# A change to a kernel

A Trainium2 kernel in raw Bass. Each change is traced through the code before it is run; then its result is given, and at the end why.

## The inputs

From the reference program:

~~~python
kernel_name = 'mk_adaln_ffn_d1_seqx_r4_045ed9'
_drawn_inputs = setup_inputs
def setup_inputs(seed: int=0):
    np.random.seed(seed)
    _w = jnp.asarray
    def _rec_inputs():
        import jax
        import jax.numpy as jnp
        _rk = jax.random.key(seed)
        x = -1.394e-06 + 0.9999 * jax.random.normal(jax.random.fold_in(_rk, 1), (64, 64, 512), jnp.float32)
        _lenS = 64 - jax.random.randint(jax.random.fold_in(_rk, 7), (64,), 0, max(1, 64 // 4) + 1, jnp.int32)
        _lenS2 = 64 - jax.random.randint(jax.random.fold_in(_rk, 8), (64,), 0, max(1, 64 // 4) + 1, jnp.int32)
        cond_2048 = -0.00499425 + 1.0058 * jax.random.normal(jax.random.fold_in(_rk, 11), (64, 512), jnp.float32)
        return (x, cond_2048)
    x, cond_2048 = _rec_inputs()
    def _L0_cond_setup():
        import jax, jax.numpy as jnp
        import numpy as np
        B, T, D = (16, 128, 512)
        key = jax.random.key(seed)
        k0, k1, k2, k3 = jax.random.split(key, 4)
        scale = 1.0 / np.sqrt(D)
        return {'initial_state': jax.random.normal(k0, (B, D), jnp.float32), 'inputs': jax.random.normal(k1, (B, T, D), jnp.float32), 'W_ih': jax.random.normal(k2, (D, 3 * D), jnp.float32) * scale, 'W_hh': jax.random.normal(k3, (D, 3 * D), jnp.float32) * scale, 'b_ih': jnp.zeros((3 * D,), jnp.float32), 'b_hh': jnp.zeros((3 * D,), jnp.float32)}
    _L0_cond_all = _L0_cond_setup()
    _L0_cond_in = {k: v for k, v in _L0_cond_all.items() if k in ('W_ih', 'W_hh', 'b_ih', 'b_hh')}
    del _L0_cond_all
    def _L0_ffn_setup():
        import jax, jax.numpy as jnp
        import numpy as np
        EPS = 1e-07
        def per_token_quant_int8(x, eps=EPS):
            absmax = jnp.max(jnp.abs(x), axis=-1, keepdims=True)
            scale = jnp.maximum(absmax, eps) / 127.0
            q = jnp.clip(jnp.round(x / scale), -128, 127).astype(jnp.int8)
            return (q, scale)
        key = jax.random.key(seed)
        k1, k2, k3, k4 = jax.random.split(key, 4)
        B, S, IN, OUT = (4, 1024, 512, 512)
        x = jax.random.normal(k1, (B, S, IN), dtype=jnp.float32)
        weight = jax.random.randint(k2, (OUT, IN), -127, 128, dtype=jnp.int32).astype(jnp.int8)
        w_scale = jax.random.uniform(k3, (OUT, 1), dtype=jnp.float32) * 0.01 + 0.0001
        bias = jax.random.normal(k4, (OUT,), dtype=jnp.float32)
        return {'x': x, 'weight': weight, 'w_scale': w_scale, 'bias': bias}
    _L0_ffn_all = _L0_ffn_setup()
    _L0_ffn_in = {k: v for k, v in _L0_ffn_all.items() if k in ('weight', 'w_scale', 'bias')}
    del _L0_ffn_all
    return {'x': x, 'cond_2048': cond_2048, 'L0_cond_W_ih': _L0_cond_in['W_ih'], 'L0_cond_W_hh': _L0_cond_in['W_hh'], 'L0_cond_b_ih': _L0_cond_in['b_ih'], 'L0_cond_b_hh': _L0_cond_in['b_hh'], 'L0_ffn_weight': _L0_ffn_in['weight'], 'L0_ffn_w_scale': _L0_ffn_in['w_scale'], 'L0_ffn_bias': _L0_ffn_in['bias']}
def setup_inputs(seed=0):
    import zlib
    import numpy as np
    out = dict(_drawn_inputs(seed))
    spreads = {'L0_cond_b_ih': (0.0, 0.1), 'L0_cond_b_hh': (0.0, 0.1)}
    factors = {}
    for name, (base, spread) in spreads.items():
        noise = np.random.default_rng([zlib.crc32(name.encode()), seed]).standard_normal(out[name].shape)
        drawn = base * np.exp(spread * noise) if base else spread * noise
        out[name] = jnp.asarray(drawn.astype(out[name].dtype))
    for name, factor in factors.items():
        out[name] = (out[name] * factor).astype(out[name].dtype)
    return out
~~~

## The kernel

This version passes the check below. Parts that the changes do not touch are left out, as marked.

~~~python
from contextlib import ExitStack
import concourse.bass as bass
from concourse import mybir
def gru_int8_kernel(nc, x_cols, x, cond, W_ih, W_hh, b_ih, b_hh, weight_t, w_scale, ffn_bias, out):
    F32, F32R = mybir.dt.float32, mybir.dt.float32r
    BF16, F16 = mybir.dt.bfloat16, mybir.dt.float16
    I8, I32 = mybir.dt.int8, mybir.dt.int32
    ALU, ACT = mybir.AluOpType, mybir.ActivationFunctionType
    AXIS_X = mybir.AxisListType.X
    B, T, D = x.shape
    P = 128
    K = D // P
    HALF = D // 2
    G = 3 * D
    RZ = 2 * HALF
    PAIRS = T // 2
    BODY = 4
    TRIPS = T // BODY
    FILL = 2
    RING = BODY
    N0 = 2 * RZ
    EPS, QMAX = 1e-7, 127.0
    MAGIC = 1.5 * 2.0 ** 23
    ctx = ExitStack()
    with ctx:
        def sb(name, shape, dt=F32):
            return ctx.enter_context(nc.sbuf_tensor(name, shape, dt))
        def bank(name):
            return ctx.enter_context(nc.psum_tensor(name, [P, 512], F32))
        def sem(name):
            return ctx.enter_context(nc.semaphore(name))
# ... lines 32 to 36 left out
        ffn_w = sb("ffn_w", [P, K, D], BF16)
# ... lines 38 to 40 left out
        warm = sb("warm", [P, 4 * P], BF16)
        wscale_row = sb("wscale_row", [P, D])
        fbias_row = sb("fbias_row", [P, D])
        ident = sb("ident", [P, P])
# ... lines 45 to 50 left out
        hT = sb("hT", [P, RING, K, B])
        rz = sb("rz", [P, RZ])
        omz = sb("omz", [P, HALF])
        zh = sb("zh", [P, HALF])
        absmax = sb("absmax", [P, 1])
        absmax_other = sb("absmax_other", [P, 1])
        scale = sb("scale", [P, 2, 1])
        inv = sb("inv", [P, 1])
        inv_wide = sb("inv_wide", [P, P])
        scaled = sb("scaled", [P, K, P])
        rounded = sb("rounded", [P, K, P])
        q = sb("q", [P, K, P], BF16)
        acc_scaled = sb("acc_scaled", [P, D])
# ... lines 64 to 71 stand in the diff
        def gi_bank(p, i):
            if isinstance(p, int) and p == 1 and i < 2:
                return (ps_ffn, ps_tok)[i]
            return ps_gi[i]
        gate = ps_n[:, HALF:]
        wih_loaded = [sem(f"wih_loaded{piece}") for piece in range(3 * K)]
        whh_rz_loaded = [sem(f"whh_rz_loaded{k}") for k in range(K)]
        whh_n_loaded = [sem(f"whh_n_loaded{k}") for k in range(K)]
        biases_loaded, h0_loaded = sem("biases_loaded"), sem("h0_loaded")
        ffn_consts_loaded, w8_loaded = sem("ffn_consts_loaded"), sem("w8_loaded")
        zeroed, ident_ready = sem("zeroed"), sem("ident_ready")
        warm_ready, x0_lo_ready = sem("warm_ready"), sem("x0_lo_ready")
# ... lines 84 to 87 left out
        gi_done = [sem(f"gi_done{i}") for i in range(3)]
        gi_used = [sem(f"gi_used{i}") for i in range(3)]
        rz_done, n_done = sem("rz_done"), sem("n_done")
        rz_pre_ready, rz_ready = sem("rz_pre_ready"), sem("rz_ready")
        hn_b_ready, r_hn_ready = sem("hn_b_ready"), sem("r_hn_ready")
        n_pre_ready, n_ready = sem("n_pre_ready"), sem("n_ready")
        omz_ready, zh_ready = sem("omz_ready"), sem("zh_ready")
        omz_n_ready, h_ready = sem("omz_n_ready"), sem("h_ready")
        hT_done, hT_ready = sem("hT_done"), sem("hT_ready")
        absmax_ready, absmax_other_ready = sem("absmax_ready"), sem("absmax_other_ready")
        scale_ready, inv_ready, inv_wide_ready = sem("scale_ready"), sem("inv_ready"), sem("inv_wide_ready")
# ... lines 99 to 106 stand in the diff
            if not (isinstance(count, int) and count <= 0):
# ... lines 108 to 123 stand in the diff
            if is_pair(p):
                eng.wait_ge(acc_scaled_ready, p + 1)
                wait(eng, y_ready, p)
                eng.tensor_tensor(ffn16[:], acc_scaled[:], fbias_row[:], ALU.add).then_inc(ffn16_ready, 1)
                eng.wait_ge(ffn16_ready, p + 1)
                eng.wait_ge(x_tok_loaded[s], 16 * (p - s) + 32)
                wait(eng, y_stored[s], 16 * (p - s))
                eng.tensor_tensor(y_tok[:, s], x_tok[:, s], ffn16[:], ALU.add).then_inc(y_ready, 1)
        block = ctx.enter_context(nc.Block())
        @block.sync
        def _(sp):
# ... lines 135 to 144 left out
            def load_x_tok(p, s):
                if is_pair(p):
                    wait(sp, y_ready, p - 1)
                    for t2 in range(2):
                        sp.dma_start(x_tok[t2 * B:(t2 + 1) * B, s], x_steps[bass.ds(2 * p + t2, 1)]
                                     ).then_inc(x_tok_loaded[s], 16)
            def store_y(p, s):
                if is_pair(p):
                    sp.wait_ge(y_ready, p + 1)
                    for t2 in range(2):
                        sp.dma_start(out_steps[bass.ds(2 * p + t2, 1)], y_tok[t2 * B:(t2 + 1) * B, s]
                                     ).then_inc(y_stored[s], 16)
            load_x(0, 0)
            for piece in range(1, 3 * K):
                k, cols = piece // 3, slice((piece % 3) * RZ, (piece % 3 + 1) * RZ)
# ... lines 160 to 165 left out
            for vec, tile in ((b_ih, bias_rzn), (b_hh, bias_hh)):
                gates = vec.rearrange("(a g h c) -> h a g c", a=1, g=3, h=2)
                for half in range(2):
                    sp.dma_start(tile[half * B:(half + 1) * B].rearrange("p (g c) -> p g c", g=3),
                                 gates[half].broadcast_to([B, 3, HALF])).then_inc(biases_loaded, 16)
            for j in range(2):
                for k in (j, 2 + j):
                    sp.dma_start(whh[:, k, 0:N0], W_hh[k * P:(k + 1) * P, 0:N0]).then_inc(whh_rz_loaded[k], 16)
            for j in range(2):
                for k in (j, 2 + j):
                    sp.dma_start(whh[:, k, N0:], W_hh[k * P:(k + 1) * P, N0:]).then_inc(whh_n_loaded[k], 16)
            load_x(2, 0)
            sp.dma_start(ffn_w8[:], weight_t.rearrange("(k p) n -> p k n", p=P)).then_inc(w8_loaded, 16)
            sp.dma_start(wscale_row[:], w_scale.rearrange("n a -> a n").broadcast_to([P, D])
                         ).then_inc(ffn_consts_loaded, 16)
# ... lines 181 to 186 stand in the diff
                        load_x(pair + 2, s)
# ... lines 188 to 203 stand in the diff
            pool.wait_ge(zeroed, 1)
            pool.affine_select(out=ident[:], in_=ident[:], compare_op=ALU.not_equal, fill=1.0, base=0,
                               pattern=[[-1, P]], channel_multiplier=1).then_inc(ident_ready, 1)
            def split_x_lo(p, s):
                if is_pair(p):
                    wait(pool, gi_done[2], p - 1)
                    pool.wait_ge(x_hi_ready, p + 1)
                    pool.tensor_tensor(x_lo[:, s], x_raw[:, s], x_hi[:, s].bitcast(F32), ALU.subtract
# ... lines 212 to 218 left out
            def body(trip):
                for s in range(BODY):
                    t = BODY * trip + s
                    pair, ps = 2 * trip + s // 2, s // 2
                    wait(pool, h_ready, t)
                    pool.wait_ge(rz_ready, t + 1)
                    pool.tensor_tensor(zh[:], rz[:, HALF:RZ], h[:, s % 2], ALU.mult).then_inc(zh_ready, 1)
                    pool.tensor_scalar(omz[:], rz[:, HALF:RZ], -1.0, 1.0, ALU.mult, ALU.add
                                       ).then_inc(omz_ready, 1)
                    if s % 2 == 0:
                        split_x_lo(pair + 2, ps)
# ... lines 230 to 236 stand in the diff
                if is_pair(p):
# ... lines 238 to 243 stand in the diff
                               ).then_inc(hT_ready, 1)
            act.dma_start(wih[:, 0, 0:RZ], W_ih[0:P, 0:RZ]).then_inc(wih_loaded[0], 16)
            split_x_hi(0, 0)
            for piece in range(3 * K):
                k, cols = piece // 3, slice((piece % 3) * RZ, (piece % 3 + 1) * RZ)
                act.wait_ge(wih_loaded[piece], 16)
                act.activation(wih_hi[:, k, cols], wih[:, k, cols], ACT.Copy).then_inc(wih_hi_ready, 1)
# ... lines 251 to 253 left out
            def body(trip):
                for s in range(BODY):
                    t = BODY * trip + s
                    pair = 2 * trip + s // 2
                    act.wait_ge(rz_pre_ready, t + 1)
# ... lines 259 to 266 stand in the diff
                    if s % 2 == 0 and not (isinstance(t, int) and t == 0):
                        split_x_hi(pair + 2, s // 2)
            steps(act, body)
        @block.vector
        def _(dve):
            dve.memset(warm[:], 1.0).then_inc(warm_ready, 1)
            dve.memset(ones[:], 1.0)
            dve.wait_ge(x_hi_ready, 1)
            dve.tensor_tensor(x_lo[:, 0], x_raw[:, 0], x_hi[:, 0].bitcast(F32), ALU.subtract
                              ).then_inc(x0_lo_ready, 1)
            for piece in range(3 * K):
                k, cols = piece // 3, slice((piece % 3) * RZ, (piece % 3 + 1) * RZ)
                dve.wait_ge(wih_hi_ready, piece + 1)
                dve.tensor_tensor(wih_lo[:, k, cols], wih[:, k, cols], wih_hi[:, k, cols].bitcast(F32), ALU.subtract
                                  ).then_inc(wih_lo_ready, 1)
            dve.wait_ge(biases_ready, 1)
            def take_gi(p, ps, i):
                if not is_pair(p):
                    return
                dve.wait_ge(gi_done[i], p + 1)
                for t2 in range(2):
                    tok = slice(t2 * B, (t2 + 1) * B)
                    for half in ((i,) if i < 2 else (0, 1)):
                        rows = slice(half * B, (half + 1) * B)
                        cols = slice(0, RZ) if i < 2 else slice(RZ, 3 * HALF)
                        src = gi_bank(p, i)[tok, 0:RZ] if i < 2 else gi_bank(p, i)[tok, half * HALF:(half + 1) * HALF]
                        last = dve.tensor_tensor(gi[rows, ps, t2, cols], src, bias_rzn[rows, cols], ALU.add)
                last.then_inc(gi_used[i], 1)
            def row_max(u, buf, t2, ps):
                if not isinstance(u, int) or u >= 0:
                    own, other = slice(t2 * B, (t2 + 1) * B), slice((1 - t2) * B, (2 - t2) * B)
                    dve.wait_ge(h_ready, u + 1)
                    dve.tensor_reduce(absmax[:], h[:, buf], AXIS_X, ALU.max, apply_absolute_value=True
                                      ).then_inc(absmax_ready, 1)
                    dve.wait_ge(absmax_ready, u + 1)
                    dve.tensor_scalar(absmax_other[own], absmax[other], EPS, None, ALU.max
                                      ).then_inc(absmax_other_ready, 1)
                    dve.wait_ge(absmax_other_ready, u + 1)
                    dve.tensor_scalar(scale[own, ps], absmax[own], absmax_other[own], 1.0 / QMAX, ALU.max, ALU.mult
                                      ).then_inc(scale_ready, 1)
            def invert(p, ps, rows, u, nth):
                if is_pair(p):
                    dve.wait_ge(scale_ready, u + 1)
                    dve.reciprocal(inv[rows], scale[rows, ps]).then_inc(inv_ready, 1)
                    dve.wait_ge(inv_ready, nth + 1)
# ... lines 312 to 333 stand in the diff
                    dve.wait_ge(inv_cols_done, p + 1)
                    wait(dve, rounded_ready, p)
                    for t2 in range(2):
                        tok = slice(t2 * B, (t2 + 1) * B)
                        last = dve.tensor_tensor(scaled[:, :, tok], hT[:, slots[t2]],
                                                 ps_tok[:, tok].rearrange("p (a b) -> p a b", a=1
                                                                          ).broadcast_to([P, K, B]), ALU.mult)
                    last.then_inc(scaled_ready, 1)
                    dve.wait_ge(scaled_ready, p + 1)
                    dve.tensor_scalar(rounded[:], scaled[:], MAGIC, MAGIC + 127.0, ALU.add, ALU.min
                                      ).then_inc(rounded_ready, 1)
                    dve.wait_ge(rounded_ready, p + 1)
                    wait(dve, ffn_done, p)
                    dve.tensor_scalar(q[:], rounded[:], MAGIC - 128.0, MAGIC, ALU.max, ALU.subtract
                                      ).then_inc(q_ready, 1)
            def scale_acc(p, ps):
                if is_pair(p):
                    dve.wait_ge(ffn_done, p + 1)
                    wait(dve, ffn16_ready, p)
                    dve.scalar_tensor_tensor(acc_scaled[:], ps_ffn[:], scale[:, ps], wscale_row[:],
                                             ALU.mult, ALU.mult).then_inc(acc_scaled_ready, 1)
            for i in (2, 0, 1):
                take_gi(0, 0, i)
            def body(trip):
# ... lines 358 to 378 stand in the diff
                    dve.wait_ge(hn_b_ready, t + 1)
                    dve.wait_ge(rz_ready, t + 1)
                    dve.tensor_tensor(gate, gate, rz[:, 0:HALF], ALU.mult).then_inc(r_hn_ready, 1)
                    dve.wait_ge(r_hn_ready, t + 1)
                    dve.wait_ge(gi_used[2], pair + 1)
                    dve.tensor_tensor(gate, gate, gi[:, ps, t2, RZ:], ALU.add
# ... lines 385 to 392 stand in the diff
                    dve.wait_ge(omz_n_ready, t + 1)
                    dve.wait_ge(zh_ready, t + 1)
                    dve.tensor_tensor(h[:, (s + 1) % 2], gate, zh[:], ALU.add).then_inc(h_ready, 1)
                    if isinstance(t, int) and t == 0:
                        dve.wait_ge(w8_loaded, 16)
                        dve.tensor_copy(ffn_w[:].rearrange("p k n -> p (k n)"),
# ... lines 399 to 422 stand in the diff
            def gi_matmuls(p, ps, i, k_range):
                if not is_pair(p):
                    return
                if k_range[0] == 0:
                    if gi_bank(p, i) is ps_gi[i]:
                        wait(pe, gi_used[i], p)
                    pe.wait_ge(x_lo_ready, p)
                cols = slice(i * RZ, (i + 1) * RZ)
                for k in k_range:
                    for part, (xs, ws) in enumerate(PARTS):
                        last = pe.matmul(gi_bank(p, i)[:], xs[:, ps, k], ws[:, k, cols],
                                         start=(k == 0 and part == 0), stop=(k == K - 1 and part == 2))
                if k_range[-1] == K - 1:
                    last.then_inc(gi_done[i], 1)
            def transpose_h(t_next, buf):
                for j in range(2):
                    last = pe.transpose(ps_hT[:, j * P:(j + 1) * P], h[:, buf, j * P:(j + 1) * P], ident[:])
                last.then_inc(hT_done, 1)
            chunks = [(j, half, 2 * half + j) for j in range(2) for half in range(2)]
            def h_products(slot, first):
                for i, (j, kh, k) in enumerate(chunks):
                    if first:
                        pe.wait_ge(whh_rz_loaded[k], 16)
                    for half in range(2):
                        last = pe.matmul(ps_rz[half * B:(half + 1) * B, :], hT[:, slot, 2 * j + kh],
                                         whh[:, k, half * RZ:(half + 1) * RZ], start=(i == 0), stop=(i == K - 1))
                last.then_inc(rz_done, 1)
                for i, (j, kh, k) in enumerate(chunks):
                    if first:
                        pe.wait_ge(whh_n_loaded[k], 16)
                    for half in range(2):
                        last = pe.matmul(ps_n[half * B:(half + 1) * B, 0:HALF], hT[:, slot, 2 * j + kh],
                                         whh[:, k, N0 + half * HALF:N0 + (half + 1) * HALF],
                                         start=(i == 0), stop=(i == K - 1))
                last.then_inc(n_done, 1)
            def transpose_inv(p, nth, cols):
                if is_pair(p):
                    pe.wait_ge(inv_wide_ready, nth + 1)
                    pe.transpose(cols[:, 0:P], inv_wide[:], ident[:]).then_inc(inv_cols_done, 1)
            def ffn_products(p):
                if is_pair(p):
                    pe.wait_ge(q_ready, p + 1)
                    wait(pe, acc_scaled_ready, p)
# ... lines 466 to 471 stand in the diff
                last = pe.matmul(ps_gi[i][:], xs[:, 0, k], ws[:, k, i * RZ:(i + 1) * RZ],
                                 start=(k == 0 and part == 0), stop=(k == K - 1 and part == 2))
                if k == K - 1 and part == 2:
                    last.then_inc(gi_done[i], 1)
            pe.wait_ge(warm_ready, 1)
            for _ in range(WARM):
                pe.matmul(ps_ffn[:], warm[:, 0:P], warm[:], start=True, stop=True)
# ... lines 479 to 494 left out
            gi_matmuls(1, 1, 2, range(1))
            def body(trip):
                for s in range(BODY):
                    t = BODY * trip + s
                    pair, ps, t2 = 2 * trip + s // 2, s // 2, s % 2
                    pe.wait_ge(hT_ready, t + 1)
                    h_products(s, isinstance(t, int) and t == 0)
                    if isinstance(t, int) and t == 0:
                        gi_matmuls(1, 1, 2, range(1, K))
                        gi_matmuls(2, 0, 0, range(1))
# ... lines 505 to 540 stand in the diff
    import concourse.bacc as bacc
    from concourse.bass_utils import run_bass_kernel_spmd
    b, t, d = x.shape
    x_cols = np.ascontiguousarray(
        np.asarray(x).reshape(b, t // 2, 2, d // 128, 128).transpose(1, 4, 3, 2, 0)).reshape(t // 2, 128, -1)
    weight_t = np.ascontiguousarray(np.asarray(L0_ffn_weight).T).view(np.int32)
# ... lines 547 to 563 left out
~~~

## The check

Each version is built for the chip and then run in the instruction-level simulator with its race detector on. The run must end, and the outputs must be finite and agree with the reference within bounds. A version can fail by a data race, a semaphore race, a deadlock, NaN or inf, wrong values, a read of memory that it has not written, or a refusal by the build. The simulator fills memory that was never written with NaN and refuses most reads of bytes that still belong to an earlier tile.

## Change 1, to the kernel above

~~~diff
--- before.py
+++ after.py
@@ -64,8 +64,20 @@
         ffn16 = sb("ffn16", [P, D], F16)
         x_tok = sb("x_tok", [P, 2, D])
         y_tok = sb("y_tok", [P, 2, D])
-        tail_acc = sb("tail_acc", [P, D])
-        tail_ffn16 = sb("tail_ffn16", [P, D], F16)
+        wscale_half = sb("wscale_half", [P, HALF])
+        fbias_half = sb("fbias_half", [P, HALF])
+        tail_x = sb("tail_x", [P, 2, HALF])
+        tail_y = sb("tail_y", [P, 2, HALF])
+        tail_absmax = sb("tail_absmax", [P, 2, 1])
+        tail_other = sb("tail_other", [P, 2, 1])
+        tail_scale = sb("tail_scale", [P, 2, 1])
+        tail_inv = sb("tail_inv", [P, 2, 1])
+        tail_clipped = sb("tail_clipped", [P, HALF])
+        tail_rounded = sb("tail_rounded", [P, 2, HALF])
+        tail_qT = sb("tail_qT", [P, 2, 2, P], BF16)
+        tail_acc = sb("tail_acc", [P, HALF])
+        tail_scaled = sb("tail_scaled", [P, HALF])
+        tail_ffn16 = sb("tail_ffn16", [P, 2, HALF], F16)
         ps_rz, ps_n, ps_hT = bank("ps_rz"), bank("ps_n"), bank("ps_hT")
         ps_gi = [bank("ps_gi_rz0"), bank("ps_gi_rz1"), bank("ps_gi_n")]
         ps_tok, ps_ffn = bank("ps_tok"), bank("ps_ffn")
@@ -99,8 +111,16 @@
         inv_cols_done, scaled_ready = sem("inv_cols_done"), sem("scaled_ready")
         rounded_ready, q_ready, ffn_done = sem("rounded_ready"), sem("q_ready"), sem("ffn_done")
         acc_scaled_ready, ffn16_ready, y_ready = sem("acc_scaled_ready"), sem("ffn16_ready"), sem("y_ready")
-        tail_acc_ready, tail_ffn16_ready, tail_y_ready = sem("tail_acc_ready"), sem("tail_ffn16_ready"), sem("tail_y_ready")
-        tail_ffn_done = [sem("tail_ffn_done0"), sem("tail_ffn_done1")]
+        halves_loaded, tail_x_loaded = sem("halves_loaded"), sem("tail_x_loaded")
+        tail_absmax_ready, tail_other_ready = sem("tail_absmax_ready"), sem("tail_other_ready")
+        tail_scale_ready, tail_inv_ready = sem("tail_scale_ready"), sem("tail_inv_ready")
+        tail_clipped_ready, tail_rounded_ready = sem("tail_clipped_ready"), sem("tail_rounded_ready")
+        tail_qT_done, tail_qT_ready, tail_ffn_done = sem("tail_qT_done"), sem("tail_qT_ready"), sem("tail_ffn_done")
+        tail_acc_ready, tail_scaled_ready = sem("tail_acc_ready"), sem("tail_scaled_ready")
+        tail_x1_ready, last_acc_ready, last_ffn16_ready = sem("tail_x1_ready"), sem("last_acc_ready"), sem("last_ffn16_ready")
+        tail0_ffn16_ready, tail0_y_ready = sem("tail0_ffn16_ready"), sem("tail0_y_ready")
+        tail1_acc_ready, tail1_ffn16_ready, tail1_y_ready = sem("tail1_acc_ready"), sem("tail1_ffn16_ready"), sem("tail1_y_ready")
+        last_y_ready, tail_stored = sem("last_y_ready"), sem("tail_stored")
         x_tok_loaded = [sem("x_tok_loaded0"), sem("x_tok_loaded1")]
         y_stored = [sem("y_stored0"), sem("y_stored1")]
         def wait(eng, semaphore, count):
@@ -108,16 +128,18 @@
                 eng.wait_ge(semaphore, count)
         LAST = PAIRS - 1
         WARM = 9
-        def is_last(trip):
-            return isinstance(trip, int) and trip == TRIPS - 1
+        def is_step(t, which):
+            return isinstance(t, int) and t == which
+        HEADS = [slice(0, B), slice(B, P)]
         def is_pair(p):
             return not isinstance(p, int) or 0 <= p < PAIRS
         def steps(eng, body):
             for trip in range(FILL):
                 body(trip)
-            with eng.Fori(FILL, TRIPS - 1) as trip:
+            with eng.Fori(FILL, TRIPS - 2) as trip:
                 body(trip)
-            body(TRIPS - 1)
+            for trip in range(TRIPS - 2, TRIPS):
+                body(trip)
         x_steps = x.rearrange("b t d -> t b d")
         out_steps = out.rearrange("b t d -> t b d")
         def finish_y(eng, p, s):
@@ -181,6 +203,16 @@
             sp.dma_start(fbias_row[:], ffn_bias.rearrange("(a n) -> a n", a=1).broadcast_to([P, D])
                          ).then_inc(ffn_consts_loaded, 16)
             def body(trip):
+                if isinstance(trip, int) and trip == 1:
+                    for half, rows in enumerate(HEADS):
+                        cols = slice(half * HALF, (half + 1) * HALF)
+                        sp.dma_start(wscale_half[rows], w_scale[cols].rearrange("n a -> a n").broadcast_to([B, HALF])
+                                     ).then_inc(halves_loaded, 16)
+                        sp.dma_start(fbias_half[rows], ffn_bias[cols].rearrange("(a n) -> a n", a=1
+                                                                                ).broadcast_to([B, HALF])
+                                     ).then_inc(halves_loaded, 16)
+                        for i in range(2):
+                            sp.dma_start(tail_x[rows, i], x_steps[T - 2 + i, :, cols]).then_inc(tail_x_loaded, 16)
                 for s in range(2):
                     pair = 2 * trip + s
                     if not (isinstance(trip, int) and pair == 0):
@@ -188,16 +220,16 @@
                     load_x_tok(pair - 1, 1 - s)
                     store_y(pair - 2, s)
             steps(sp, body)
-            load_x_tok(LAST, 1)
-            store_y(LAST - 1, 0)
-            for side in range(2):
-                cols = slice(side * HALF, (side + 1) * HALF)
-                sp.wait_ge(tail_y_ready, side + 1)
-                for t2 in range(2):
-                    sp.dma_start(out_steps[T - 2 + t2, :, cols], y_tok[t2 * B:(t2 + 1) * B, 1, cols]
-                                 ).then_inc(y_stored[1], 16)
-            sp.wait_ge(y_stored[0], 32 * (PAIRS // 2))
-            sp.wait_ge(y_stored[1], 32 * (PAIRS // 2) + 32)
+            for i, semaphore in enumerate((tail0_y_ready, tail1_y_ready)):
+                sp.wait_ge(semaphore, 1)
+                for half in ((0, 1) if i == 0 else (0,)):
+                    sp.dma_start(out_steps[T - 2 + i, :, half * HALF:(half + 1) * HALF], tail_y[HEADS[half], i]
+                                 ).then_inc(tail_stored, 16)
+            sp.wait_ge(last_y_ready, 1)
+            sp.dma_start(out_steps[T - 4], y_tok[0:B, 0]).then_inc(tail_stored, 16)
+            sp.wait_ge(y_stored[0], 32 * (PAIRS // 2 - 1))
+            sp.wait_ge(y_stored[1], 32 * (PAIRS // 2 - 1))
+            sp.wait_ge(tail_stored, 16 * 6)
         @block.gpsimd
         def _(pool):
             pool.memset(ident[:], 0.0).then_inc(zeroed, 1)
@@ -230,7 +262,18 @@
                     else:
                         finish_y(pool, pair - 2, ps)
             steps(pool, body)
-            finish_y(pool, LAST - 1, 0)
+            pool.wait_ge(halves_loaded, 64)
+            pool.wait_ge(tail_x_loaded, 64)
+            pool.wait_ge(tail_acc_ready, 1)
+            pool.tensor_tensor(tail_scaled[:], tail_acc[:], wscale_half[:], ALU.mult).then_inc(tail_scaled_ready, 1)
+            pool.wait_ge(tail_scaled_ready, 1)
+            pool.tensor_tensor(tail_ffn16[:, 0], tail_scaled[:], fbias_half[:], ALU.add).then_inc(tail0_ffn16_ready, 1)
+            pool.wait_ge(tail0_ffn16_ready, 1)
+            pool.tensor_tensor(tail_y[:, 0], tail_x[:, 0], tail_ffn16[:, 0], ALU.add).then_inc(tail0_y_ready, 1)
+            pool.wait_ge(last_ffn16_ready, 1)
+            pool.wait_ge(x_tok_loaded[0], 16 * (LAST - 1) + 32)
+            pool.wait_ge(y_stored[0], 16 * (LAST - 1))
+            pool.tensor_tensor(y_tok[:, 0], x_tok[:, 0], ffn16[:], ALU.add).then_inc(last_y_ready, 1)
         @block.scalar
         def _(act):
             def split_x_hi(p, s):
@@ -238,6 +281,10 @@
                     wait(act, gi_done[2], p - 1)
                     act.wait_ge(x_loaded[s], 8 * (p - s) + 16)
                     act.activation(x_hi[:, s], x_raw[:, s], ACT.Copy).then_inc(x_hi_ready, 1)
+            def copy_qT(i, bank_):
+                act.wait_ge(tail_qT_done, i + 1)
+                act.activation(tail_qT[:, i].rearrange("p j n -> p (j n)"), bank_[:, 0:HALF], ACT.Copy, bias=-MAGIC
+                               ).then_inc(tail_qT_ready, 1)
             def copy_hT(t_next, slot):
                 act.wait_ge(hT_done, t_next + 1)
                 act.activation(hT[:, slot].rearrange("p k b -> p (k b)"), ps_hT[:, 0:2 * P], ACT.Copy
@@ -259,8 +306,23 @@
                     act.activation(rz[:], ps_rz[:], ACT.Sigmoid).then_inc(rz_ready, 1)
                     if isinstance(t, int) and t == 0:
                         split_x_hi(2, 0)
+                    if is_step(t, T - 1):
+                        copy_qT(0, ps_gi[1])
                     act.wait_ge(n_pre_ready, t + 1)
                     act.activation(gate, gate, ACT.Tanh).then_inc(n_ready, 1)
+                    if is_step(t, T - 1):
+                        act.wait_ge(tail_ffn_done, 1)
+                        act.activation(tail_acc[:], ps_gi[2][:, 0:HALF], ACT.Copy, scale=tail_scale[:, 0]
+                                       ).then_inc(tail_acc_ready, 1)
+                        act.wait_ge(tail_x_loaded, 64)
+                        act.wait_ge(scaled_ready, LAST)
+                        act.activation(ps_tok[:, HALF:], tail_x[:, 1], ACT.Copy).then_inc(tail_x1_ready, 1)
+                        copy_qT(1, ps_hT)
+                        act.wait_ge(tail1_y_ready, 1)
+                        act.dma_start(out_steps[T - 1, :, HALF:], tail_y[HEADS[1], 1]).then_inc(tail_stored, 16)
+                        act.wait_ge(last_y_ready, 1)
+                        act.dma_start(out_steps[T - 3], y_tok[B:P, 0]).then_inc(tail_stored, 16)
+                        continue
                     if s % 2 == 0:
                         wait(act, scaled_ready, pair - 1)
                     copy_hT(t + 1, (s + 1) % RING)
@@ -312,22 +374,29 @@
                     wait(dve, inv_cols_done, nth)
                     dve.tensor_scalar(inv_wide[rows], ones[rows], inv[rows], None, ALU.mult
                                       ).then_inc(inv_wide_ready, 1)
-            def quantize_last(t2, nth, cols, slot):
-                tok = slice(t2 * B, (t2 + 1) * B)
-                dve.wait_ge(inv_cols_done, nth + 1)
-                if t2 == 1:
-                    dve.wait_ge(hT_ready, T + 1)
-                dve.wait_ge(rounded_ready, nth)
-                dve.tensor_tensor(scaled[:, :, tok], hT[:, slot],
-                                  cols[:, tok].rearrange("p (a b) -> p a b", a=1).broadcast_to([P, K, B]), ALU.mult
-                                  ).then_inc(scaled_ready, 1)
-                dve.wait_ge(scaled_ready, nth + 1)
-                dve.tensor_scalar(rounded[:, :, tok], scaled[:, :, tok], MAGIC, MAGIC + 127.0, ALU.add, ALU.min
-                                  ).then_inc(rounded_ready, 1)
-                dve.wait_ge(rounded_ready, nth + 1)
-                dve.wait_ge(ffn_done, LAST)
-                dve.tensor_scalar(q[:, :, tok], rounded[:, :, tok], MAGIC - 128.0, MAGIC, ALU.max, ALU.subtract
-                                  ).then_inc(q_ready, 1)
+            def tail_step(i):
+                buf = (T - 1 + i) % 2
+                dve.wait_ge(h_ready, T - 1 + i)
+                dve.tensor_reduce(tail_absmax[:, i], h[:, buf], AXIS_X, ALU.max, apply_absolute_value=True
+                                  ).then_inc(tail_absmax_ready, 1)
+                dve.wait_ge(tail_absmax_ready, i + 1)
+                for own in range(2):
+                    dve.tensor_scalar(tail_other[HEADS[own], i], tail_absmax[HEADS[1 - own], i], EPS, None, ALU.max
+                                      ).then_inc(tail_other_ready, 1)
+                dve.wait_ge(tail_other_ready, 2 * i + 2)
+                dve.tensor_scalar(tail_scale[:, i], tail_absmax[:, i], tail_other[:, i], 1.0 / QMAX, ALU.max, ALU.mult
+                                  ).then_inc(tail_scale_ready, 1)
+                dve.wait_ge(tail_scale_ready, i + 1)
+                dve.reciprocal(tail_inv[:, i], tail_scale[:, i]).then_inc(tail_inv_ready, 1)
+                dve.wait_ge(tail_inv_ready, i + 1)
+                clipped = tail_clipped[:] if i == 0 else ps_rz[:, HALF:]
+                if i == 1:
+                    dve.wait_ge(rz_ready, T)
+                dve.tensor_scalar(clipped, h[:, buf], tail_inv[:, i], 127.0, ALU.mult, ALU.min
+                                  ).then_inc(tail_clipped_ready, 1)
+                dve.wait_ge(tail_clipped_ready, i + 1)
+                dve.tensor_scalar(tail_rounded[:, i], clipped, -128.0, MAGIC, ALU.max, ALU.add
+                                  ).then_inc(tail_rounded_ready, 1)
             def quantize(p, ps):
                 if is_pair(p):
                     slots = (1, 2) if ps == 0 else (3, 0)
@@ -358,21 +427,37 @@
                 for s in range(BODY):
                     t = BODY * trip + s
                     pair, ps, t2 = 2 * trip + s // 2, s // 2, s % 2
-                    if t2 == 0:
+                    if is_step(t, T - 5):
+                        take_gi(LAST - 1, 0, 1)
+                        scale_acc(LAST - 4, 1)
+                    elif is_step(t, T - 4):
+                        take_gi(LAST - 1, 0, 2)
+                        quantize(LAST - 3, 0)
+                    elif is_step(t, T - 3):
+                        take_gi(LAST, 1, 0)
+                        scale_acc(LAST - 3, 0)
+                    elif is_step(t, T - 2):
+                        take_gi(LAST, 1, 1)
+                        take_gi(LAST, 1, 2)
+                        quantize(LAST - 2, 1)
+                    elif is_step(t, T - 1):
+                        quantize(LAST - 1, 0)
+                        scale_acc(LAST - 2, 1)
+                        tail_step(0)
+                    elif t2 == 0:
                         take_gi(pair + 1, 1 - ps, 0)
                         quantize(pair - 2, ps)
                     else:
                         take_gi(pair + 1, 1 - ps, 1)
                         take_gi(pair + 1, 1 - ps, 2)
                         scale_acc(pair - 2, ps)
-                        if is_last(trip) and s == BODY - 1:
-                            quantize(LAST - 1, 0)
                     dve.wait_ge(rz_done, t + 1)
                     dve.wait_ge(gi_used[0], pair + 1)
                     dve.wait_ge(gi_used[1], pair + 1)
                     dve.tensor_tensor(ps_rz[:], ps_rz[:], gi[:, ps, t2, 0:RZ], ALU.add
                                       ).then_inc(rz_pre_ready, 1)
-                    row_max(t - 1, s % 2, 1 - t2, 1 - ps if t2 == 0 else ps)
+                    if not is_step(t, T - 1):
+                        row_max(t - 1, s % 2, 1 - t2, 1 - ps if t2 == 0 else ps)
                     dve.wait_ge(n_done, t + 1)
                     dve.tensor_tensor(gate, ps_n[:, 0:HALF], bias_hn[:], ALU.add
                                       ).then_inc(hn_b_ready, 1)
@@ -385,8 +470,6 @@
                                       ).then_inc(n_pre_ready, 1)
                     if t2 == 0:
                         invert(pair - 1, 1 - ps, slice(0, P), t - 1, pair - 1)
-                    elif is_last(trip) and s == BODY - 1:
-                        invert(LAST, 1, slice(0, B), T - 2, LAST)
                     dve.wait_ge(n_ready, t + 1)
                     dve.wait_ge(omz_ready, t + 1)
                     dve.tensor_tensor(gate, gate, omz[:], ALU.mult).then_inc(omz_n_ready, 1)
@@ -399,24 +482,22 @@
                                         ffn_w8[:].rearrange("p k n -> p (k n)").bitcast(I8)).then_inc(ffn_w_ready, 1)
                         dve.wait_ge(ffn_consts_loaded, 32)
             steps(dve, body)
-            row_max(T - 1, 0, 1, 1)
-            invert(LAST, 1, slice(B, P), T - 1, LAST + 1)
-            quantize_last(0, LAST, ps_tok, 3)
-            quantize_last(1, LAST + 1, ps_gi[0], 0)
-            scale_acc(LAST - 1, 0)
-            dve.wait_ge(x_tok_loaded[1], 16 * (LAST - 1) + 32)
-            dve.wait_ge(y_stored[1], 16 * (LAST - 1))
-            for side, acc in enumerate((ps_rz, ps_n)):
-                cols = slice(side * HALF, (side + 1) * HALF)
-                dve.wait_ge(tail_ffn_done[side], 1)
-                dve.scalar_tensor_tensor(tail_acc[:, cols], acc[:, 0:HALF], scale[:, 1], wscale_row[:, cols],
-                                         ALU.mult, ALU.mult).then_inc(tail_acc_ready, 1)
-                dve.wait_ge(tail_acc_ready, side + 1)
-                dve.tensor_tensor(tail_ffn16[:, cols], tail_acc[:, cols], fbias_row[:, cols], ALU.add
-                                  ).then_inc(tail_ffn16_ready, 1)
-                dve.wait_ge(tail_ffn16_ready, side + 1)
-                dve.tensor_tensor(y_tok[:, 1, cols], x_tok[:, 1, cols], tail_ffn16[:, cols], ALU.add
-                                  ).then_inc(tail_y_ready, 1)
+            tail_step(1)
+            dve.wait_ge(ffn_done, LAST)
+            dve.wait_ge(y_ready, LAST - 1)
+            dve.scalar_tensor_tensor(ps_ffn[:], ps_ffn[:], scale[:, 0], wscale_row[:], ALU.mult, ALU.mult
+                                     ).then_inc(last_acc_ready, 1)
+            dve.wait_ge(last_acc_ready, 1)
+            dve.tensor_tensor(ffn16[:], ps_ffn[:], fbias_row[:], ALU.add).then_inc(last_ffn16_ready, 1)
+            dve.wait_ge(halves_loaded, 64)
+            dve.wait_ge(tail_ffn_done, 2)
+            dve.scalar_tensor_tensor(ps_rz[:, 0:HALF], ps_rz[:, 0:HALF], tail_scale[:, 1], wscale_half[:],
+                                     ALU.mult, ALU.mult).then_inc(tail1_acc_ready, 1)
+            dve.wait_ge(tail1_acc_ready, 1)
+            dve.tensor_tensor(tail_ffn16[:, 1], ps_rz[:, 0:HALF], fbias_half[:], ALU.add).then_inc(tail1_ffn16_ready, 1)
+            dve.wait_ge(tail1_ffn16_ready, 1)
+            dve.wait_ge(tail_x1_ready, 1)
+            dve.tensor_tensor(tail_y[:, 1], ps_tok[:, HALF:], tail_ffn16[:, 1], ALU.add).then_inc(tail1_y_ready, 1)
         @block.tensor
         def _(pe):
             PARTS = ((x_hi, wih_hi), (x_lo, wih_hi), (x_hi, wih_lo))
@@ -466,6 +547,67 @@
                     for i, (j, kh, k) in enumerate(chunks):
                         last = pe.matmul(ps_ffn[:], q[:, 2 * j + kh], ffn_w[:, k], start=(i == 0), stop=(i == K - 1))
                     last.then_inc(ffn_done, 1)
+            def keep_clock(n):
+                for _ in range(n):
+                    pe.matmul(ps_gi[0][:], warm[:, 0:P], warm[:], start=True, stop=True)
+            def transpose_tail_q(i, bank_):
+                pe.wait_ge(tail_rounded_ready, i + 1)
+                for j in range(2):
+                    last = pe.transpose(bank_[:, j * P:(j + 1) * P], tail_rounded[:, i, j * P:(j + 1) * P], ident[:])
+                last.then_inc(tail_qT_done, 1)
+            def tail_products(i, bank_):
+                pe.wait_ge(tail_qT_ready, i + 1)
+                for n, (j, kh, k) in enumerate(chunks):
+                    for half in range(2):
+                        last = pe.matmul(bank_[half * B:(half + 1) * B, 0:HALF], tail_qT[:, i, j, kh * B:(kh + 1) * B],
+                                         ffn_w[:, k, half * HALF:(half + 1) * HALF], start=(n == 0), stop=(n == K - 1))
+                last.then_inc(tail_ffn_done, 1)
+            def late_fill(t):
+                if t == T - 7:
+                    transpose_inv(LAST - 4, LAST - 4, ps_tok)
+                    gi_matmuls(LAST - 1, 0, 0, range(K))
+                elif t == T - 6:
+                    gi_matmuls(LAST - 1, 0, 1, range(1, K))
+                    ffn_products(LAST - 4)
+                    gi_matmuls(LAST - 1, 0, 2, range(1))
+                elif t == T - 5:
+                    transpose_inv(LAST - 3, LAST - 3, ps_tok)
+                    gi_matmuls(LAST - 1, 0, 2, range(2, K))
+                    gi_matmuls(LAST, 1, 0, range(2))
+                elif t == T - 4:
+                    gi_matmuls(LAST, 1, 0, range(3, K))
+                    ffn_products(LAST - 3)
+                    gi_matmuls(LAST, 1, 1, range(2))
+                elif t == T - 3:
+                    transpose_inv(LAST - 2, LAST - 2, ps_tok)
+                    gi_matmuls(LAST, 1, 1, range(3, K))
+                    gi_matmuls(LAST, 1, 2, range(K - 1))
+                elif t == T - 2:
+                    ffn_products(LAST - 2)
+                    pe.wait_ge(gi_used[0], PAIRS)
+                    keep_clock(4)
+                    transpose_inv(LAST - 1, LAST - 1, ps_tok)
+                    keep_clock(2)
+                else:
+                    pe.wait_ge(gi_used[1], PAIRS)
+                    transpose_tail_q(0, ps_gi[1])
+                    ffn_products(LAST - 1)
+                    pe.wait_ge(gi_used[2], PAIRS)
+                    tail_products(0, ps_gi[2])
+                    keep_clock(4)
+            def later_fill(t):
+                if t == T - 7:
+                    gi_matmuls(LAST - 1, 0, 1, range(1))
+                elif t == T - 6:
+                    gi_matmuls(LAST - 1, 0, 2, range(1, 2))
+                elif t == T - 5:
+                    gi_matmuls(LAST, 1, 0, range(2, 3))
+                elif t == T - 4:
+                    gi_matmuls(LAST, 1, 1, range(2, 3))
+                elif t == T - 3:
+                    gi_matmuls(LAST, 1, 2, range(K - 1, K))
+                else:
+                    keep_clock(3)
             def first_gi(piece, part):
                 k, i = piece // 3, piece % 3
                 xs, ws = PARTS[part]
@@ -505,36 +647,35 @@
                     elif isinstance(t, int) and t == 1:
                         gi_matmuls(2, 0, 0, range(2, K))
                         gi_matmuls(2, 0, 1, range(K - 2))
+                    elif isinstance(t, int) and t > T - 8:
+                        late_fill(t)
                     elif t2 == 0:
                         gi_matmuls(pair + 1, 1 - ps, 1, range(K - 1, K))
                         ffn_products(pair - 2)
                         gi_matmuls(pair + 1, 1 - ps, 2, range(K - 1))
-                        if is_last(trip) and s == BODY - 2:
-                            transpose_inv(LAST - 1, LAST - 1, ps_tok)
                     else:
-                        if is_last(trip) and s == BODY - 1:
-                            ffn_products(LAST - 1)
-                            transpose_inv(LAST, LAST, ps_tok)
-                        else:
-                            transpose_inv(pair - 1, pair - 1, ps_tok)
+                        transpose_inv(pair - 1, pair - 1, ps_tok)
                         gi_matmuls(pair + 2, ps, 0, range(K))
                         gi_matmuls(pair + 2, ps, 1, range(K - 2))
+                    if is_step(t, T - 1):
+                        continue
                     pe.wait_ge(h_ready, t + 1)
                     transpose_h(t + 1, (s + 1) % 2)
                     if isinstance(t, int) and t == 0:
                         gi_matmuls(2, 0, 0, range(1, 2))
+                    elif isinstance(t, int) and t > T - 8:
+                        later_fill(t)
                     elif t2 == 0:
                         gi_matmuls(pair + 1, 1 - ps, 2, range(K - 1, K))
                     else:
                         gi_matmuls(pair + 2, ps, 1, range(K - 2, K - 1))
             steps(pe, body)
-            transpose_inv(LAST, LAST + 1, ps_gi[0])
-            pe.wait_ge(q_ready, LAST + 2)
-            for side, acc in enumerate((ps_rz, ps_n)):
-                for i, (j, kh, k) in enumerate(chunks):
-                    last = pe.matmul(acc[:, 0:HALF], q[:, 2 * j + kh], ffn_w[:, k, side * HALF:(side + 1) * HALF],
-                                     start=(i == 0), stop=(i == K - 1))
-                last.then_inc(tail_ffn_done[side], 1)
+            keep_clock(12)
+            pe.wait_ge(hT_ready, T)
+            transpose_tail_q(1, ps_hT)
+            keep_clock(3)
+            pe.wait_ge(tail_rounded_ready, 2)
+            tail_products(1, ps_rz)
 def kernel(x, cond_2048, L0_cond_W_ih, L0_cond_W_hh, L0_cond_b_ih, L0_cond_b_hh,
            L0_ffn_weight, L0_ffn_w_scale, L0_ffn_bias):
     import numpy as np
~~~

### Trace

1. The diff, hunk by hunk.
 - Buffers: adds wscale_half, fbias_half, tail_x, tail_y, tail_absmax/other/scale/inv, tail_clipped, tail_rounded, tail_qT, tail_scaled; reshapes tail_acc and tail_ffn16. No new PSUM bank.
 - Semaphores: a new tail set replaces the old one.
 - steps: Fori(2, 14), then trips 14 and 15 unrolled; is_step, HEADS.
 - SP: constants and tail_x loaded at trip 1; new final stores (tail_y, y_tok slot 0).
 - Pool: tail arithmetic and the last y_tok.
 - ACT: copy_qT, tail_acc, ps_tok[:, HALF:], two stores, `continue`.
 - DVE: tail_step, rescheduled take_gi/quantize/scale_acc for t=59..63, new epilogue.
 - PE: keep_clock, transpose_tail_q, tail_products, late_fill, later_fill, new epilogue.

2. Constants: B=64, T=64, D=512, K=4, HALF=256, PAIRS=32, LAST=31. Trip 14 is t=56..59 and trip 15 is t=60..63. `t > T - 8` selects 57..63. SBUF growth is about 10 KiB. The weights (4 x 24 KiB) plus all other buffers come to roughly 180 KiB against about 208, so space is far from the limit.

3. Is every gi piece of pairs 29..31 computed once, in order?
 - t=55: (29,0), then (29,1) k0-2. t=56 (generic): (29,1) k3 and (29,2) k0-3.
 - t=57: (30,0) all, (30,1) k0. t=58: (30,1) k1-3, (30,2) k0, k1.
 - t=59: (30,2) k2-3, (31,0) k0-1, k2. t=60: (31,0) k3, (31,1) k0-1, k2.
 - t=61: (31,1) k3, (31,2) k0-2, k3.
 Each group begins at k0 with start and ends at k3 with its increment, in its own bank. Complete.

4. Do the takes match? On DVE, t=57 takes (29,1) and (29,2), t=58 (30,0), t=59 (30,1), t=60 (30,2), t=61 (31,0), t=62 (31,1) and (31,2).
 - PE waits for gi_used[1]>=30 late in t=57 and for gi_used[2]>=30 in t=58; both come from DVE t=57.
 - (31,0) at t=59 wants gi_used[0]>=31, given at t=58. (31,1) at t=60 wants gi_used[1]>=31, given at t=59. (31,2) at t=61 wants gi_used[2]>=31, given at t=60.
 - DVE at t=60 wants gi_used[0] and [1] >=31, and [2]>=31 for the n part, just taken. At t=62 all three reach 32, and gi_done[2]=32 comes from PE before h_products(62). No cycle.

5. Split ring: ACT's split_x_hi(31,1) at t=58 waits for gi_done[2]>=30, reached at PE t=56. PE wants x_lo_ready>=31 first at t=59, the same step at which the generic schedule needs it. Closed.

6. The quantize chain.
 - quantize(28) is at t=60, 29 at t=62, 30 at t=63. scale_acc(27) is at t=59, 28 at t=61, 29 at t=63.
 - transpose_inv(28) is at PE t=59, 29 at t=61, 30 at t=62. ffn_products(28) is at t=60, 29 at t=62, 30 at t=63.
 - transpose_inv(30) wants inv_wide_ready 31. invert(30) runs on DVE at t=62 before `dve.wait_ge(n_ready, t + 1)`, and row_max(61) precedes it. It needs nothing that PE issues later.
 - ps_tok is reused there; DVE has waited on scaled_ready 30 before producing inv_wide.
 - hT: at t=62 ACT waits for scaled_ready>=30 and puts h63 in slot 3. quantize(30) reads slots 1 and 2, which hold h61 and h62; nothing overwrites them.

7. Can t=63 deadlock? DVE: quantize(30), scale_acc(29), tail_step(0) (needs h_ready 63), then rz_done. PE: h_products, the gi_used[1] wait, the tail transpose (tail_rounded_ready 1), ffn(30) (q_ready 31, acc_scaled_ready 30), tail_products(0) (tail_qT_ready 1). ACT: sigmoid, copy_qT(0), tanh, then tail_ffn_done 1. Each wait points at earlier work of the others; PE no longer waits for h_ready 64. Closed.

8. Does tail_step read the right state? The output of t=62 is in h[:, 1] and buf = 63 % 2 = 1. The output of t=63 is in h[:, 0] and buf = 64 % 2 = 0. tail_other swaps the halves, so each row obtains the maximum over both halves of its batch row. Both increments are awaited (2*i+2). Every dependent DVE pair has a semaphore; the Trainium skill's vector page says the DRAIN alone would not make these safe. Clipping to [-128, 127] before the MAGIC addition gives the same integers as clipping after it.

9. Is the transposed layout right? Block j of the transpose has partition = column j*128+p and free index = half*64+b, so `tail_qT[:, i, j, kh * B:(kh + 1) * B]` is feature chunk k=2*kh+j, matching chunks. The values MAGIC+q pass an fp32 transpose, and ACT adds -MAGIC in fp32, leaving integers of magnitude at most 128, exact in bf16. The output halves lie on partitions 0-63 and 64-127. By the Trainium skill's PSUM page, start clears bits per bank and quadrant, so the two groups do not disturb each other.

10. PSUM reuse.
 - ps_gi[0]: keep_clock only after gi_used[0]=32. ps_gi[1] and ps_gi[2]: after their 32.
 - ps_hT: after hT_ready 64, when ACT has copied h63.
 - ps_rz[:, HALF:]: DVE writes after rz_ready 64, reads it, then gives tail_rounded_ready 2. PE's tail_products(1) on that bank waits for that, so no collision.
 - ps_tok[:, HALF:]: ACT writes after scaled_ready>=31, the exact total, so DVE's quantize(30) reads are over. DVE reads it after tail_x1_ready.
 - ps_ffn: DVE rescales in place after ffn_done 31; PE writes it no more.
 Closed bank by bank.

11. Are operands legal? Pool touches only SBUF. Each DVE operation has at most one PSUM tensor input, and its PSUM outputs are fp32. ACT scale is a [P,1] pointer and bias an immediate, which the engine takes. tail_acc's scale is ordered through tail_rounded_ready, PE and tail_ffn_done.

12. Pair 30: DVE writes ffn16 after y_ready>=30, meaning Pool's finish_y(29) has read the old one. Pool then waits for x_tok_loaded[0]>=512 (16 loads of 32) and y_stored[0]>=480 (15 stores), both totals. The stores go to steps 60 and 61 from rows 0-63 and 64-127.

13. Tail stores and counts: halves_loaded gets 4 DMAs =64, tail_x_loaded 4 =64. tail_stored gets SP 2+1+1 and ACT 2, total 96. y_stored ends at 480 on each side, as waited. tail_x rows carry the same column half as tail_y, and `x_steps[T - 2 + i]` matches steps 62 and 63. SP waits tail0, tail1, last; nobody depends on SP there except through earlier loads and stores.

14. Numerics: acc*scale then *wscale, then the fp16 bias sum, keeps the former order for both tail steps.

15. Weighing: no fault was found. The riskiest new access is PE's tail_products(1) into ps_rz, whose other half DVE has just used as scratch; `pe.wait_ge(tail_rounded_ready, 2)` closes it, with `dve.wait_ge(rz_ready, T)` closing the earlier ACT read. What remains is a builder rule on the ACT.Copy operands. The forecast is a pass.

Verdict before the run: it passes the check (chance of passing: 88 in 100).

### Result

The version passed the check. It also gave the right result on a Trainium2 chip.

## Why change 1 passed

A near version failed with a data race:

~~~text
PsumBankConflict: PSUM bank conflict (core 0): Activation WRITE(ps_tok) and the earlier DVE READ(ps_tok) both use PSUM bank 6, partitions 0-31, and nothing orders them: the earlier instruction is DVE instruction #1049 and engine Activation is only synchronized with DVE instructions through #1047.
Prior Instruction I-1439 : DVE TensorTensor out=[dt.float32@scaled_set+64:[[512, 128], [128, 4], [1, 64]]] in=[dt.float32@hT_set+512:[[1024, 128], [1, 256]], dt.float32@ps_tok_set+64:[[512, 128], [0, 4], [1, 64]]] op=AluOpType.mult  update:S[scaled_ready]++1
[cut]
~~~

From that version to this one:

~~~diff
--- before.py
+++ after.py
@@ -315,4 +315,7 @@
                         act.activation(tail_acc[:], ps_gi[2][:, 0:HALF], ACT.Copy, scale=tail_scale[:, 0]
                                        ).then_inc(tail_acc_ready, 1)
+                        act.wait_ge(tail_x_loaded, 64)
+                        act.wait_ge(scaled_ready, LAST)
+                        act.activation(ps_tok[:, HALF:], tail_x[:, 1], ACT.Copy).then_inc(tail_x1_ready, 1)
                         copy_qT(1, ps_hT)
                         act.wait_ge(tail1_y_ready, 1)
@@ -324,8 +327,4 @@
                         wait(act, scaled_ready, pair - 1)
                     copy_hT(t + 1, (s + 1) % RING)
-                    if is_step(t, T - 2):
-                        act.wait_ge(tail_x_loaded, 64)
-                        act.wait_ge(inv_cols_done, LAST)
-                        act.activation(ps_tok[:, HALF:], tail_x[:, 1], ACT.Copy).then_inc(tail_x1_ready, 1)
                     if s % 2 == 0 and not (isinstance(t, int) and t == 0):
                         split_x_hi(pair + 2, s // 2)
~~~

The delicate access is ACT's write `ps_tok[:, HALF:]`, which stages `tail_x[:, 1]` in PSUM. DVE's `quantize(30, 0)` at t=63 reads the inverse scales from columns 0 to 127 of the same bank. The columns are disjoint, but the Trainium skill's PSUM page makes bank and quadrant the unit of conflict.

In this version `act.wait_ge(scaled_ready, LAST)` stands before the write. Each `quantize` increments `scaled_ready` once, on its second read of `ps_tok`. The quantizes of pairs 0 to 30 give exactly 31, so the wait covers the last read. It also covers PE's transpose into that bank, on which DVE waited.

The near version wrote at t=62 after `act.wait_ge(inv_cols_done, LAST)`. That count shows only that PE filled the bank, not that DVE read it. Its other wait, `wait(act, scaled_ready, pair - 1)`, reached only 30, which covers pair 29. The message names the unordered read: a DVE TensorTensor, #1049, on `ps_tok_set+64` and `hT_set+512` that updates `scaled_ready`. With RING slot size 256, offset 512 is slot 2, the second slot of `quantize(30, 0)`.

The rule comes from the message and that page. The near version on a chip: not run.

The trace in hindsight. The forecast was right. Step 10 decided it: "ACT writes after scaled_ready>=31, the exact total, so DVE's quantize(30) reads are over", which is the order the near version lacked. Recounted: pairs 0 to 30 are 31 increments. Step 15 ranked the `ps_rz` write as riskiest, while the near run places the danger in `ps_tok`. Its remaining doubt about a builder rule on the ACT.Copy operands was a guess; the build and run settle it. Step 2's space total leans on left-out buffers.

To carry over. When a change parks data in the unused columns of a PSUM bank, check that the writer waits for the last reader's completion in that bank and quadrant, because a semaphore from the bank's producer does not order the reads that come after its fill.
